# A change to a kernel

A Trainium2 kernel in raw Bass. Each change is traced through the code before it is run; then its result is given, and at the end why.

## The inputs

The reference program's inputs, by name, type and shape:

~~~text
x: float32 [2, 192, 64, 64]
L0_conv_w_qkv: float32 [576, 192]
L0_conv_b_qkv: float32 [576]
L0_conv_w_dw: float32 [576, 1, 3, 3]
L0_conv_b_dw: float32 [576]
L0_conv_w_proj: float32 [192, 192]
L0_conv_b_proj: float32 [192]
L0_conv_temperature: float32 [4, 1, 1]
L1_conv_ln_w: float32 [192]
L1_conv_ln_b: float32 [192]
L1_conv_Wq: float32 [192, 192]
L1_conv_Wk: float32 [192, 192]
L1_conv_Wv: float32 [192, 192]
L1_conv_w1: float32 [1]
L1_conv_w2: float32 [1]
~~~

## The kernel

This version passes the check below. Parts that the changes do not touch are left out, as marked.

~~~python
from contextlib import ExitStack
import concourse.bass as bass
from concourse import mybir
F32 = mybir.dt.float32
F16 = mybir.dt.float16
F32R = mybir.dt.float32r
ALU = mybir.AluOpType
ACT = mybir.ActivationFunctionType
AX_X = mybir.AxisListType.X
B, C, HH, WW = 2, 192, 64, 64
N = HH * WW
HEADS, HD = 4, 48
CT, CP = 2, 96
P = 128
HALF = 64
KR = HALF + HD
CH = 512
NCH = N // CH
KT = N // P
NB = 1024
NBL = N // NB
ROWS = CH // WW
TAPS = 9
PW = WW + 2
SPLIT = 256.0
ROOT = 16.0
SAFE = 60.0
REST = P - 2 * HD
TAIL = HD - REST
MOVES = 16 * (4 + 4 + 2 + 4)
TILES_PAIR = 3
PR = 4
PAIRS = B * HEADS // 2
CONV_OPS = 2 * TAPS
SUM_M = 32
USE_FIRST = 8 + 2 + 8 + 8
USE_EVEN = 8 + 2 + 8
USE_ODD = 8 + 2 + 8 + 8
USE_PAIR = USE_EVEN + USE_ODD
def group_norm_and_store(nc, x, consts, z_dram):
    with ExitStack() as ctx:
        def sb(name, shape, dt=F32):
            return ctx.enter_context(nc.sbuf_tensor(name, shape, dt))
        def sem(name):
            return ctx.enter_context(nc.semaphore(name))
        NT = B * CT
# ... lines 47 to 56 left out
        ps = ctx.enter_context(nc.psum_tensor("gn_ps", [P, 2, CH], F32))
# ... lines 58 to 66 left out
        with nc.Block() as block:
            @block.sync
            def _(sp):
                for i in range(NT):
                    sp.dma_start(xin[:, i, :], x[i // CT, (i % CT) * CP:(i % CT + 1) * CP, :]).then_inc(x_in[i], 16)
                    if i == 0:
                        sp.dma_start(group[:, :], consts["group"]).then_inc(group_in, 16)
                for i in range(NT):
                    sp.wait_ge(z_made, i + 1)
                    sp.dma_start(z_dram[i // CT, (i % CT) * CP:(i % CT + 1) * CP, :], xin[:, i, :]).then_inc(z_out, 16)
                sp.wait_ge(z_out, 16 * NT)
            @block.gpsimd
            def _(pool):
                pool.memset(half[:, :], -0.5).then_inc(powed, 1)
                pool.wait_ge(powed, 1)
                pool.wait_ge(pow_asked, 1)
                pool.tensor_tensor(y[:, :], var[:, :], half[:, :], ALU.pow).then_inc(powed, 1)
            @block.tensor
            def _(pe):
                pe.wait_ge(group_in, 16)
                for k, src in enumerate((mean, var)):
                    pe.wait_ge(asked, k + 1)
                    pe.matmul(ps[0:CP, k, 0:NT], group[:, :], src[:, :], start=True, stop=True).then_inc(summed, 1)
            @block.vector
            def _(dve):
                n = [0]
                def link(ins):
                    n[0] += 1
                    ins.then_inc(vec, 1)
                    dve.wait_ge(vec, n[0])
# ... lines 97 to 107 left out
                link(dve.tensor_tensor(dev[:, :], dev[:, :], dev[:, :], ALU.mult))
                dve.tensor_tensor(var[:, :], mv[:, :, 1], dev[:, :], ALU.add).then_inc(asked, 1)
                dve.wait_ge(summed, 2)
                dve.wait_ge(asked, 2)
                dve.tensor_scalar(var[:, :], ps[0:CP, 1, 0:NT], 1e-5, None, ALU.add).then_inc(pow_asked, 1)
                dve.wait_ge(powed, 2)
                dve.wait_ge(pow_asked, 1)
# ... lines 115 to 120 left out
GAIN = 64.0
FARTHEST = 14.0
SPAN = 8192.0
REACH = 8
class Uses:
    def __init__(self, base):
        self.base, self.n = base, 0
    def next(self):
        self.n += 1
        return self.base + self.n - 1, (self.n - 1) % 2
def layer0(nc, z_dram, w_qkv, vecs, temperature, consts, ss_dram, rn_dram, den_dram, o_dram):
    with ExitStack() as ctx:
        def sb(name, shape, dt=F32):
            return ctx.enter_context(nc.sbuf_tensor(name, shape, dt))
        def psum(name, shape):
            return ctx.enter_context(nc.psum_tensor(name, shape, F32))
        def sem(name):
            return ctx.enter_context(nc.semaphore(name))
        ZS = 4
# ... lines 140 to 208 left out
        STEPS = NBL * KT
        NCONST = 3
        with nc.Block() as block:
            @block.sync
            def _(sp):
# ... lines 214 to 216 left out
                def load_w(slot, tile):
                    sp.dma_start(w[:, slot, :, :].rearrange("p c (h o) -> p c h o", h=2)[:, :, :, 0:HD],
                                 w_qkv[tile]).then_inc(w_in[slot], 16)
                    for h in range(2):
                        sp.dma_start(vec[h * HALF:h * HALF + HD, slot, :], vecs[tile, h]).then_inc(w_in[slot], 16)
                def load_z(chunks, tile, batch, taken):
                    for c in chunks:
                        if taken is not None:
                            sp.wait_ge(help_full, taken + c % ZS)
                        sp.dma_start(z[:, c % ZS, :, :],
                                     z_dram[batch, :, c * CH:(c + 1) * CH].rearrange("(t p) n -> p t n", p=CP)
                                     ).then_inc(z_in[c % ZS], 16)
                def denominators(g, j):
                    at = NBL * g + j
                    sp.wait_ge(acc_free, at + 3)
                    sp.dma_start(den_dram[bass.ds(g, 1), j * NB:(j + 1) * NB].rearrange("o (h n) -> (o h) n", h=2),
                                 acc_s[HD::HALF, :]).then_inc(den_out, 16)
                    sp.wait_ge(den_out, 16 * (at + 1))
                    for h in range(2):
                        sp.dma_start(rden[h * HALF:h * HALF + HD, :],
                                     den_dram[bass.ds(g, 1), j * NB + h * CH:j * NB + (h + 1) * CH].partition_broadcast(HD)
                                     ).then_inc(den_in, 16)
                def store_block(g, j):
                    sp.wait_ge(o_op, NBL * g + j + 2)
                    for h in range(2):
                        sp.dma_start(o_dram[g, :, j * NB + h * CH:j * NB + (h + 1) * CH],
                                     o_s[h * HALF:h * HALF + HD, j % 2, :]).then_inc(o_out, 16)
                    sp.wait_ge(o_out, 32 * (NBL * g + j + 1))
                    sp.sem_inc(o_stored, 1)
                def sums_out(free_needed, k):
                    sp.wait_ge(help_free, free_needed)
                    for q in range(2):
                        for h in range(2):
                            sp.dma_start(ss_dram[h:h + 1, q * N // 2:(q + 1) * N // 2].rearrange("o (c n) -> (o c) n", c=4),
                                         ss[h * (SUM_M - 1)::SUM_M, q, :]).then_inc(ss_out, 16)
                    sp.wait_ge(ss_out, 64 * k + 64)
                    sp.dma_start(nrm[:, :, :], ss_dram.rearrange("h (p t) -> p h t", p=P)).then_inc(ss_in, 16)
                def norms_out(k):
                    sp.wait_ge(norm_op, 5 * k + 5)
                    sp.dma_start(rn_dram.rearrange("h (p t) -> p h t", p=P), nry[:, :, :]).then_inc(rn_out, 16)
                    sp.wait_ge(rn_out, 16 * k + 16)
                    for h in range(2):
                        sp.dma_start(sq[h * HALF:h * HALF + HD, :],
                                     rn_dram[h:h + 1, :].partition_broadcast(HD)).then_inc(rn_in, 16)
# ... lines 261 to 346 left out
                def prepare(k, convs):
                    pool.wait_ge(conv_op, CONV_OPS * convs)
                    for c in range(4):
                        cols = slice(c * NB, (c + 1) * NB)
                        pool.tensor_tensor(sq[:, cols], qk[:, cols], qk[:, cols], ALU.mult).then_inc(sq_done, 1)
                    pool.wait_ge(norm_asked, k + 1)
                    pool.tensor_tensor(nry[:, :, :], nrm[:, :, :], mhalf[:, :, :], ALU.pow).then_inc(powed, 1)
                    for c in range(4):
                        pool.wait_ge(unit_op, 8 * k + 2 * c + 2)
                        pool.tensor_tensor(lo[:, c % 2, :], u[:, :], hi[:, c % 2, :], ALU.subtract).then_inc(lo_done, 1)
# ... lines 357 to 360 left out
                def pair(i, last):
                    prepare(2 * i + 1, 3 * i + 3)
                    if not last:
                        prepare(2 * i + 2, 3 * i + 4)
# ... lines 365 to 368 left out
            def _(act):
                def head(slot, g):
                    act.wait_ge(cur_set, g + 1)
                    for a in range(STEPS):
                        act.wait_ge(scores, 2 * (STEPS * g + a) + 2)
                        if a >= PR or not isinstance(g, int) or g > 0:
                            act.wait_ge(pv_done, STEPS * g + a - PR + 1)
                        act.activation(prob[:, a % PR, :], ps_s[:, a % 2, :], ACT.Exp,
                                       bias=cur[:, slot:slot + 1], scale=1.0 / SPLIT).then_inc(exped, 1)
                act.sem_inc(exped, 2)
                head(0, 0)
# ... lines 380 to 384 left out
            def _(pe):
                def project(slot, tile, c, use):
                    n, bank = use
                    helper_free(n)
                    pe.wait_ge(z_in[c % ZS], 16 * (2 * tile + c // ZS + 1))
                    for t in range(CT):
                        ins = pe.matmul(ps_h[0:KR, bank, :], w[:, slot, t, 0:KR], z[:, c % ZS, t, :],
                                        start=(t == 0), stop=(t == CT - 1))
                    ins.then_inc(help_full, 1)
                def helper_free(n):
                    if not isinstance(n, int) or n >= 2:
                        pe.wait_ge(help_free, n - 1)
                def sums(q, k, use):
                    n, bank = use
                    helper_free(n)
                    pe.wait_ge(sq_done, 4 * k + 2 * q + 2)
                    for c in range(4):
                        ins = pe.matmul(ps_h[c * SUM_M:(c + 1) * SUM_M, bank, :], ones_blk[0:KR, HALF - SUM_M + 1:HALF + 1],
                                        sq[:, (4 * q + c) * CH:(4 * q + c + 1) * CH], start=True, stop=True)
                    ins.then_inc(help_full, 1)
                def transpose_v(q, use):
                    n, bank = use
                    helper_free(n)
                    for m4 in range(4):
                        m = q * 4 + m4
                        ins = pe.transpose(ps_h[:, bank, m4 * P:m4 * P + KR], vv[:, m * P:(m + 1) * P], ident[0:KR, 0:KR])
                    ins.then_inc(help_full, 1)
# ... lines 412 to 443 left out
                    def weigh(a):
                        j, m = a // KT, a % KT
                        pe.wait_ge(exped, STEPS * g + a + 3)
                        if m == 0:
                            pe.wait_ge(acc_free, NBL * g + j + 1)
                        for h in range(2):
                            ins = pe.matmul(ps_a[h * HALF:(h + 1) * HALF, j % 2, :], vt[:, slot, m, :],
                                            prob[:, a % PR, h * CH:(h + 1) * CH], start=(m == 0), stop=(m == KT - 1))
                        ins.then_inc(pv_done, 1)
# ... lines 453 to 464 left out
                def even(i):
                    def prep(j, m, uses):
                        if j == 0 and m in range(3, 19, 2):
                            if m == 3:
                                pe.wait_ge(w_in[2], 48 * (i + 1))
                            project(2, 3 * i + 2, (m - 3) // 2, uses.next())
                        if j == 1 and m in (18, 22):
                            sums((m - 18) // 4, 2 * i + 1, uses.next())
                        if j == 3 and m in range(16, 32, 2):
                            transpose_v((m - 16) // 2, uses.next())
                    head(0, 2 * i, USE_FIRST + i * USE_PAIR, prep)
# ... lines 476 to 502 left out
            def _(dve):
                def full(n):
                    dve.wait_ge(help_full, n + 1)
                def evac_project(slot, c, use):
                    n, bank = use
                    full(n)
                    rows = slice(1 + c * ROWS, 1 + (c + 1) * ROWS)
                    dve.tensor_scalar(pad[:, rows, 1:WW + 1], ps_h[0:KR, bank, :].rearrange("p (r c) -> p r c", c=WW),
                                      vec[0:KR, slot, 0:1], None, ALU.add).then_inc(help_free, 1)
                def conv(slot, dst, tiles, n_free, first=0, end=CONV_OPS):
                    dve.wait_ge(help_free, n_free)
# ... lines 514 to 527 left out
                def evac_sums(q, use):
                    n, bank = use
                    full(n)
                    dve.tensor_copy(ss[:, q, :], ps_h[:, bank, :]).then_inc(help_free, 1)
                def norms_ask(k):
                    dve.wait_ge(ss_in, 16 * k + 16)
                    if not (isinstance(k, int) and k == 0):
                        dve.wait_ge(rn_out, 16 * k)
                    dve.tensor_scalar(nrm[:, :, :], nrm[:, :, :], 1e-24, None, ALU.max).then_inc(norm_asked, 1)
                def norms(k):
                    dve.wait_ge(norm_asked, k + 1)
# ... lines 539 to 545 left out
                    dve.scalar_tensor_tensor(out=nry[:, :, :], in0=nrt[:, :, :], scalar=1.5, in1=nry[:, :, :],
                                             op0=ALU.add, op1=ALU.mult).then_inc(norm_op, 1)
                    dve.wait_ge(norm_op, 5 * k + 3)
                    for h in range(2):
                        dve.tensor_scalar(nry[:, h, :], nry[:, h, :], cura[:, h:h + 1], None, ALU.mult).then_inc(norm_op, 1)
                def split(k, chunks=range(4)):
                    dve.wait_ge(rn_in, 32 * k + 32)
# ... lines 553 to 566 left out
                def evac_vt(slot, q, use):
                    n, bank = use
                    full(n)
                    dve.tensor_copy(vt[:, slot, q * 4:(q + 1) * 4, 0:HD],
                                    ps_h[:, bank, :].rearrange("p (m d) -> p m d", d=P)[:, :, slot * HALF:slot * HALF + HD]
                                    ).then_inc(help_free, 1)
                def set_cur(slot, g):
                    dve.wait_ge(vstep, 4)
                    if not (isinstance(g, int) and g == 0):
                        dve.wait_ge(exped, STEPS * (g - 1) + 3)
                    dve.tensor_copy(cur[:, slot:slot + 1], tabs[:, bass.ds(g, 1)]).then_inc(cur_set, 1)
                def copy_acc(g, j):
                    dve.wait_ge(pv_done, STEPS * g + KT * (j + 1))
                    dve.wait_ge(o_op, NBL * g + j + 1)
                    dve.tensor_copy(acc_s[:, :], ps_a[:, j % 2, :]).then_inc(acc_free, 1)
                def finish(g, j):
                    at = NBL * g + j
                    dve.wait_ge(acc_free, at + 3)
                    dve.wait_ge(den_in, 32 * (at + 1))
                    dve.reciprocal(rden[:, :], rden[:, :]).then_inc(den_over, 1)
                    dve.wait_ge(den_over, at + 1)
                    dve.wait_ge(o_stored, at + 1)
                    dve.tensor_tensor(o_s[:, j % 2, :], acc_s[:, :], rden[:, :], ALU.mult).then_inc(o_op, 1)
                dve.sem_inc(acc_free, 2)
                dve.sem_inc(o_op, 1)
                dve.wait_ge(const_in, 16 * NCONST)
                dve.tensor_scalar(tabs[:, :], temp[:, :], -1.0, None, ALU.mult).then_inc(vstep, 1)
                dve.wait_ge(vstep, 1)
                dve.tensor_tensor(tabs[:, :], tabs[:, :], temp[:, :], ALU.max).then_inc(vstep, 1)
                dve.wait_ge(vstep, 2)
                dve.tensor_scalar(root[:, :], tabs[:, :], 1e-30, None, ALU.max).then_inc(root_asked, 1)
                dve.tensor_scalar(tabs[:, :], tabs[:, :], -1.0, SAFE, ALU.mult, ALU.add).then_inc(vstep, 1)
                dve.wait_ge(vstep, 3)
                dve.tensor_scalar(tabs[:, :], tabs[:, :], 0.0, None, ALU.min).then_inc(vstep, 1)
                set_cur(0, 0)
                dve.memset(u[:, :], 0.0).then_inc(vstep, 1)
                dve.wait_ge(vstep, 5)
                dve.wait_ge(rooted, 1)
                dve.tensor_scalar(alpha[:, :, 1], root[:, :], ROOT, None, ALU.mult)
                dve.reciprocal(root[:, :], root[:, :]).then_inc(vstep, 1)
                dve.wait_ge(vstep, 6)
                dve.scalar_tensor_tensor(out=alpha[:, :, 0], in0=temp[:, :], scalar=SPLIT / ROOT, in1=root[:, :],
# ... lines 609 to 706 left out
def layer1(nc, x, o_dram, weights, consts, m_dram, r_dram, res_dram, q_dram, out):
    with ExitStack() as ctx:
        def sb(name, shape, dt=F32, scope=None):
            return (scope or ctx).enter_context(nc.sbuf_tensor(name, shape, dt))
        def psum(name, shape):
            return ctx.enter_context(nc.psum_tensor(name, shape, F32))
        def sem(name):
            return ctx.enter_context(nc.semaphore(name))
        QB = 1024
        NQ = N // QB
        RB = KT
        GR = 4
        NG = KT // GR
        PRO = 8 * 3 + 16
        USE = PRO + RB * NQ
        MX, CO = NQ + 3, 6
        KC = KT // NQ
        HIGH_ACT = (2, 3)
        RT = 2 * C // P
        QT = 4
        MORE = C - P
        gp = sb("gp", [P, CT, N])
        g = gp[0:CP, :, :]
        prob = [gp[:, s, :] for s in range(2)]
        vb = sb("vb", [P, N])
        rn = sb("rn", [P, N])
        sqr = [vb, rn]
        v_hl = sb("v_hl", [P, KT, 2 * C], F16)
        wq = sb("wq", [CP, CT, C])
# ... lines 736 to 741 left out
        mix = sb("mix", [P, 8])
        mtmp = sb("mtmp", [P, 2])
# ... lines 744 to 753 left out
        neg = sb("neg", [P, NQ, QB])
        nbias = sb("nbias", [P, 2, NQ])
        nbmin = sb("nbmin", [P, 2])
        sums = sb("sums", [P, 2, NQ])
        fac = sb("fac", [P, 2, NQ])
        part = sb("part", [P, NQ])
        total = sb("total", [P, 1])
        coef = sb("coef", [P, 2, NQ])
        m1 = sb("m1", [P, 2])
        inv = sb("inv", [P, 2])
        back = sb("back", [P, 2])
# ... lines 765 to 771 left out
        top = sb("top", [P, 4])
# ... lines 773 to 824 left out
        mx_op = sem("mx_op")
        fac_made = sem("fac_made")
        relued = sem("relued")
        exped = sem("exped1")
        squared = sem("squared")
        c_op = sem("c_op")
# ... lines 831 to 837 left out
        w_done = sem("w_done")
        ob_lo_made = sem("ob_lo_made")
        ob_made = sem("ob_made")
# ... lines 841 to 843 left out
        NCONST = 9
        STAT, TOK, LN = 8, 4, 4 * NCH
        FUSE = 2
        with nc.Block() as block:
            @block.sync
            def _(sp):
                for dst, src in ((wp, weights["wp"]), (wq, weights["wq"]), (wk, weights["wk"]), (wv, weights["wv"])):
                    sp.dma_start(dst[:, :, :], src).then_inc(const_in, 16)
                sp.dma_start(pvec[:, :, :], weights["pvec"]).then_inc(const_in, 16)
                sp.dma_start(mixw[:, :], weights["mix"].partition_broadcast(P)).then_inc(const_in, 16)
                sp.dma_start(group[:, :], consts["group"]).then_inc(const_in, 16)
                sp.dma_start(meanm[:, :], consts["mean"]).then_inc(const_in, 16)
                sp.dma_start(ident[:, :], consts["ident"]).then_inc(const_in, 16)
                def image(b):
# ... lines 858 to 880 left out
                    def place_k(c):
                        cols = slice(c * CH, (c + 1) * CH)
                        s = c % 2
                        sp.wait_ge(xh_made, NCH * b + c + 1)
                        for tile, to, part, t, frm, n in ((0, 0, 0, 0, 0, 96), (0, 96, 0, 1, 0, 32), (1, 0, 0, 1, 32, 64),
                                                          (1, 64, 1, 1, 32, 64), (2, 0, 1, 0, 0, 96), (2, 96, 1, 1, 0, 32)):
                            if (tile, to) == (1, 64):
                                sp.wait_ge(xl_made, NCH * b + c + 1)
                            sp.dma_start(kst[to:to + n, tile, cols], xs[frm:frm + n, s, part, t, :]).then_inc(k_in[s], 16)
                    def store_q(c):
                        cols = slice(c * CH, (c + 1) * CH)
                        s = c % 2
                        sp.wait_ge(ql_made, NCH * b + c + 1)
                        for part in range(2):
                            r0 = 2 * P * part
                            sp.dma_start(q_dram[r0:r0 + C, cols].rearrange("(t p) n -> p t n", p=CP),
                                         qst[:, s, part, :, :]).then_inc(q_out[s], 16)
                            sp.dma_start(q_dram[r0 + C:r0 + 2 * P, cols],
                                         qst[CP - MORE:CP, s, part, 1, :]).then_inc(q_out[s], 16)
                    for c in range(NCH):
                        place_k(c)
# ... lines 902 to 905 left out
                    for s in range(2):
                        sp.wait_ge(q_out[s], 4 * 16 * NCH // 2 * (b + 1))
                    def load_q(row, s):
                        sp.wait_ge(s_full, b * USE + PRO + NQ * (row - 1))
                        sp.dma_start(qs[:, s, :, :], q_dram[:, bass.ds(row * P, P)].rearrange("(t p) n -> p t n", p=P)
                                     ).then_inc(qs_in[s], 16)
                    def load_res(row, s, first=False):
                        if not first:
                            sp.wait_ge(ot_made, RB * b + row - 1)
                        sp.dma_start(res[:, s, :, :], res_dram[b, :, bass.ds(row * P, P)].rearrange("(t p) n -> p t n", p=CP)
                                     ).then_inc(res_in[s], 16)
                    def store(row, s):
                        sp.wait_ge(ot_made, RB * b + row + 1)
                        sp.dma_start(out[b, :, bass.ds(row * P, P)].rearrange("(t p) n -> p t n", p=CP),
                                     ot[:, s, :, :]).then_inc(ot_out[s], 16)
                    def turn_chunk(row, s, c, first=False):
                        cols = slice(c * QB, (c + 1) * QB)
                        if not first:
                            sp.wait_ge(w_done, NG * (RB * b + row - 2) + 2 * c + 2)
                        sp.wait_ge(hi_made[c], RB * b + row + 1)
                        sp.dma_start_transpose(at_hi[:, s, c * KC:(c + 1) * KC, :], p_hi[:, cols]).then_inc(turned[c], 16)
                        sp.wait_ge(lo_made, NQ * (RB * b + row) + c + 1)
                        sp.dma_start_transpose(at_lo[:, s, c * KC:(c + 1) * KC, :], p_lo[:, cols]).then_inc(turned[c], 16)
                    def slot(t, s, first=False, more_q=True):
                        for c in range(NQ):
                            turn_chunk(t, s, c, first and t < 2 and b == 0)
                            if c == 0:
                                if more_q:
                                    load_q(t + 2, s)
                                if not first:
                                    store(t - 2, s)
                                load_res(t, s, first and b == 0)
                    for s in range(2):
                        sp.wait_ge(k_in[s], 6 * 16 * NCH // 2 * (b + 1))
                    load_q(0, 0)
                    load_q(1, 1)
                    slot(0, 0, True)
                    slot(1, 1, True)
                    for t in range(2, RB):
                        slot(t, t % 2, more_q=t < RB - 2)
                    for row in (RB - 2, RB - 1):
                        store(row, row % 2)
                    for s in range(2):
                        sp.wait_ge(ot_out[s], 16 * RB // 2 * (b + 1))
                for b in range(B):
                    image(b)
            @block.gpsimd
            def _(pool):
                pool.memset(spread[:, :], 1.0)
                pool.memset(mhalf[:, :], -0.5).then_inc(powed, 1)
                pool.wait_ge(powed, 1)
                pool.wait_ge(pow_asked, 1)
                pool.tensor_tensor(mix[:, 6:7], mix[:, 5:6], mhalf[:, 0:1], ALU.pow).then_inc(powed, 1)
                for b in range(B):
                    pool.wait_ge(pow_asked, 2 * b + 2)
                    pool.tensor_tensor(gst[:, 3, :], gst[:, 2, :], mhalf[0:CP, 0:CT], ALU.pow).then_inc(powed, 1)
                    pool.wait_ge(g_made, CT * b + CT)
                    for c in range(NCH):
                        cols = slice(c * CH, (c + 1) * CH)
                        pool.tensor_tensor(xg[:, :, cols], xg[:, :, cols], g[:, :, cols], ALU.add).then_inc(xg_made, 1)
                    pool.wait_ge(pow_asked, 2 * b + 3)
                    pool.tensor_tensor(ty[:, :], tv[:, :], mhalf[:, :], ALU.pow).then_inc(powed, 1)
# ... lines 968 to 971 left out
                    def split(row, s, first=False):
                        for c in range(NQ):
                            cols = slice(c * QB, (c + 1) * QB)
                            if c not in HIGH_ACT:
                                pool.wait_ge(p_made, NQ * (RB * b + row) + c + 1)
                                if not first:
                                    pool.wait_ge(turned[c], 32 * (RB * b + row))
                                pool.tensor_copy(p_hi[:, cols], prob[s][:, cols]).then_inc(hi_made[c], 1)
                            pool.wait_ge(hi_made[c], RB * b + row + 1)
                            if c == 2:
                                pool.wait_ge(p_made, NQ * (RB * b + row) + NQ)
                            pool.tensor_tensor(p_lo[:, cols], prob[s][:, cols], p_hi[:, cols], ALU.subtract).then_inc(lo_made, 1)
# ... lines 984 to 986 left out
            def _(act):
                act.wait_ge(const_in, 16 * NCONST)
                act.activation(mix[:, 0:2], mixw[:, :], ACT.Exp).then_inc(mix_exp, 1)
                for b in range(B):
                    for c in range(NCH):
# ... lines 992 to 995 left out
                    def high_x(c):
                        act.wait_ge(ln_op, LN * b + 4 * c + 4)
                        if c >= 2:
                            act.wait_ge(k_in[c % 2], 6 * 16 * (NCH // 2 * b + c // 2))
                        act.activation(xs[:, c % 2, 0, :, :], g[:, :, c * CH:(c + 1) * CH], ACT.Copy).then_inc(xh_made, 1)
                    def high_qv(c):
                        u = 24 + 2 * c
                        act.wait_ge(s_full, b * USE + u + 1)
                        if c >= 2:
                            act.wait_ge(q_out[c % 2], 4 * 16 * (NCH // 2 * b + c // 2))
                        act.activation(qst[:, c % 2, 0, :, :], ps_s[0:CP, u % 2, :].rearrange("p (t n) -> p t n", t=CT),
                                       ACT.Copy).then_inc(ph_made, 1)
                        u += 1
                        act.wait_ge(s_full, b * USE + u + 1)
                        act.activation(v_hl[:, 4 * c:4 * c + 4, 0:C], ps_s[:, u % 2, :].rearrange("p (m d) -> p m d", m=4)[:, :, 0:C],
                                       ACT.Copy).then_inc(ph_made, 1)
                    for c in range(NCH):
                        high_x(c)
                        if c >= 2:
                            high_qv(c - 2)
                    high_qv(NCH - 2)
                    high_qv(NCH - 1)
                    def relu(row, s, c, first=False):
                        cols = slice(c * QB, (c + 1) * QB)
                        act.wait_ge(mx_op, MX * (RB * b + row) + c + 1)
                        if not first:
                            act.wait_ge(p_made, NQ * (RB * b + row - 2) + c + 1)
                        act.activation(sqr[s][:, cols], neg[:, c, :], ACT.Relu, scale=top[:, 3:4]).then_inc(relued, 1)
                    def square(row, s, c):
                        cols = slice(c * QB, (c + 1) * QB)
                        act.wait_ge(relued, NQ * (RB * b + row) + c + 1)
                        act.activation(sqr[s][:, cols], sqr[s][:, cols], ACT.Square, scale=inv[:, s:s + 1]).then_inc(squared, 1)
                    def exp_piece(row, s, c, first=False):
                        act.wait_ge(mx_op, MX * (RB * b + row) + c + 1)
                        if not first:
                            act.wait_ge(lo_made, NQ * (RB * b + row - 2) + c + 1)
                        act.activation(prob[s][:, c * QB:(c + 1) * QB], neg[:, c, :], ACT.Exp,
                                       bias=nbias[:, s, c:c + 1], scale=-1.0,
                                       accum_out=sums[:, s, c:c + 1]).then_inc(exped, 1)
                    def factors(row, s):
                        act.wait_ge(mx_op, MX * (RB * b + row) + MX)
                        act.activation(fac[:, s, :], nbias[:, s, :], ACT.Exp,
                                       bias=nbmin[:, s:s + 1], scale=-1.0).then_inc(fac_made, 1)
                    def high(row, s, c, first=False):
                        cols = slice(c * QB, (c + 1) * QB)
                        act.wait_ge(p_made, NQ * (RB * b + row) + c + 1)
                        if not first:
                            act.wait_ge(turned[c], 32 * (RB * b + row))
                        act.activation(p_hi[:, cols], prob[s][:, cols], ACT.Copy).then_inc(hi_made[c], 1)
                    def slot(t, s, new=True, first=False, older=False, late=False):
                        exp_piece(t, s, NQ - 1, older)
                        factors(t, s)
                        square(t, s, 0)
                        if not isinstance(t, int) or t > 0:
                            high(t - 1, 1 - s, 3, late)
                        if new:
                            relu(t + 1, 1 - s, 0, first)
                            exp_piece(t + 1, 1 - s, 0, first)
                        square(t, s, 1)
                        if new:
                            relu(t + 1, 1 - s, 1, first)
                            exp_piece(t + 1, 1 - s, 1, first)
                        square(t, s, 2)
                        if new:
                            relu(t + 1, 1 - s, 2, first)
                            exp_piece(t + 1, 1 - s, 2, first)
                        square(t, s, 3)
                        high(t, s, 2, older and t == 0)
                        if new:
                            relu(t + 1, 1 - s, 3, first)
# ... lines 1066 to 1079 left out
            def _(pe):
# ... lines 1081 to 1086 left out
                for b in range(B):
                    n = [0]
                    def pair_free():
                        n[0] += 1
                        pe.wait_ge(s_free, b * PRO + n[0])
                        return (n[0] - 1) % 2
# ... lines 1093 to 1165 left out
                    def weigh_group(row, s, u, first=False):
                        if u == 0 and not first:
                            pe.wait_ge(ob_made, RB * b + row - 1)
                        if u % 2 == 0:
                            pe.wait_ge(turned[u // 2], 32 * (RB * b + row + 1))
                        for m in range(GR):
                            kt = u * GR + m
                            for t, (a, wide) in enumerate(((at_hi, 2 * C), (at_lo, C))):
                                ins = pe.matmul(ps_o[:, s * CH:s * CH + wide], a[:, s, kt, :], v_hl[:, kt, 0:wide],
                                                start=(kt == 0 and t == 0), stop=(kt == KT - 1 and t == 1))
                        ins.then_inc(w_done, 1)
                    def turn_output(row, s, first=False):
                        if not first:
                            pe.wait_ge(ot_made, RB * b + row - 1)
                        pe.wait_ge(ob_made, RB * b + row + 1)
                        for t in range(CT):
                            ins = pe.transpose(ps_t[0:CP, s, t * P:(t + 1) * P], ob[:, t * CP:(t + 1) * CP], ident[:, :])
                        ins.then_inc(t_full, 1)
                    def slot(t, s, j, new=True, out=True, first=False):
                        for u in range(NG):
                            if new:
                                score_half(t + 1, 1 - s, j, u)
                            if u == 2 and out:
                                turn_output(t - 2, s, first)
                            weigh_group(t - 1, 1 - s, u, first)
# ... lines 1191 to 1207 left out
            def _(dve):
# ... lines 1209 to 1211 left out
                def mix_step(ins):
                    m[0] += 1
                    ins.then_inc(mix_op, 1)
                    dve.wait_ge(mix_op, m[0])
# ... lines 1216 to 1218 left out
                mix_step(dve.tensor_scalar(mix[:, 4:6], mix[:, 0:2], mix[:, 3:4], None, ALU.mult))
                dve.tensor_scalar(mix[:, 5:6], mix[:, 5:6], 1e-30, None, ALU.max).then_inc(pow_asked, 1)
                dve.wait_ge(pow_asked, 1)
                dve.wait_ge(powed, 2)
# ... lines 1223 to 1230 left out
                k = [0]
                def reach_step(ins):
                    k[0] += 1
                    ins.then_inc(reach_op, 1)
                    dve.wait_ge(reach_op, k[0])
# ... lines 1236 to 1239 left out
                for i, matrix in enumerate((wv, wqk)):
                    reach_step(dve.scalar_tensor_tensor(out=g[:, :, i * C:(i + 1) * C], in0=matrix[:, :, :], scalar=-1.0,
                                                        in1=matrix[:, :, :], op0=ALU.mult, op1=ALU.max))
                for t in range(CT):
                    reach_step(dve.tensor_scalar(g[:, t, 0:2 * C], g[:, t, 0:2 * C], reach[:, t, 2:3], None, ALU.mult))
                    reach_step(dve.tensor_scalar(g[:, t, 2 * C:2 * C + CP], ident[0:CP, 0:CP], reach[:, t, 2:3], None, ALU.mult))
                def fit_weights():
                    dve.wait_ge(reach_full, 1)
                    dve.tensor_scalar(lift[:, :, 0:1], reach[:, :, 2:3], 1e-30, 1.0 / SPAN, ALU.max, ALU.mult)
                    dve.tensor_copy(rrow[:, :], ps_t[:, 1, HALF:HALF + C])
                    reach_step(dve.tensor_scalar(scale_v[:, :], ps_t[0:CP, 0, 0:C], 1e-30, C / SPAN, ALU.max, ALU.mult))
                    dve.reciprocal(lift[:, :, 1:2], lift[:, :, 0:1])
                    dve.reciprocal(scale_v[:, :], scale_v[:, :])
                    reach_step(dve.tensor_tensor(krow[:, :], rrow[:, :], ps_t[:, 0, C:2 * C], ALU.mult))
                    reach_step(dve.tensor_reduce(top[:, 0:1], krow[:, :], AX_X, ALU.max))
                    reach_step(dve.tensor_scalar(top[:, 1:2], top[:, 0:1], 1e-30, 1.0 / SPAN, ALU.max, ALU.mult))
                    dve.reciprocal(top[:, 2:3], top[:, 1:2])
                    reach_step(dve.tensor_scalar(top[:, 3:4], mix[:, 7:8], -GAIN, None, ALU.mult))
                    dve.scalar_tensor_tensor(out=mix[:, 6:7], in0=mix[:, 6:7], scalar=-1.0 / SPAN, in1=top[:, 1:2],
                                             op0=ALU.mult, op1=ALU.mult)
                    for t in range(CT):
                        dve.tensor_scalar(pvec[:, t, 1:3], pvec[:, t, 1:3], lift[:, t, 1:2], None, ALU.mult)
                    reach_step(dve.tensor_scalar(rrow[:, :], rrow[:, :], top[:, 2:3], None, ALU.mult))
                    for t in range(CT):
                        dve.scalar_tensor_tensor(out=wqk[:, t, :], in0=wqk[:, t, :], scalar=lift[:, t, 0:1], in1=rrow[0:CP, :],
                                                 op0=ALU.mult, op1=ALU.mult)
                        dve.scalar_tensor_tensor(out=wv[:, t, :], in0=wv[:, t, :], scalar=lift[:, t, 0:1], in1=scale_v[:, :],
                                                 op0=ALU.mult, op1=ALU.mult)
                        ins = dve.tensor_scalar(unscale[:, t:t + 1], ps_t[0:CP, 1, t * 8:t * 8 + 1], 1e-30, C / SPAN,
                                                ALU.max, ALU.mult)
                    ins.then_inc(wqk_set, 1)
                    dve.wait_ge(wqk_set, 1)
                for b in range(B):
                    n = [0]
                    st = [(STAT + NCH) * b]
                    def full():
                        n[0] += 1
                        dve.wait_ge(s_full, b * USE + n[0])
                        return (n[0] - 1) % 2
                    def stat_step(ins):
                        st[0] += 1
                        ins.then_inc(stat, 1)
                        dve.wait_ge(stat, st[0])
# ... lines 1283 to 1304 left out
                    dve.wait_ge(f_full, 1 + FUSE * b + 2)
                    dve.tensor_scalar(gst[:, 2, :], ps_o[0:CP, 8:8 + CT], 1e-5, None, ALU.add).then_inc(pow_asked, 1)
                    dve.wait_ge(pow_asked, 2 * b + 2)
                    dve.wait_ge(powed, 2 * b + 3)
# ... lines 1309 to 1311 left out
                    dve.scalar_tensor_tensor(out=gst[:, 3, :], in0=gst[:, 4, :], scalar=1.5, in1=gst[:, 3, :],
                                             op0=ALU.add, op1=ALU.mult).then_inc(g_ready, 1)
                    dve.wait_ge(g_ready, b + 1)
                    for t in range(CT):
# ... lines 1316 to 1333 left out
                    if b:
                        dve.wait_ge(r_out, 16 * b)
                    dve.tensor_scalar(tv[:, :], tv[:, :], 1e-5, None, ALU.add).then_inc(pow_asked, 1)
                    dve.wait_ge(pow_asked, 2 * b + 3)
                    dve.wait_ge(powed, 2 * b + 4)
# ... lines 1339 to 1343 left out
                    dve.scalar_tensor_tensor(out=ty[:, :], in0=tt[:, :], scalar=1.5, in1=ty[:, :],
                                             op0=ALU.add, op1=ALU.mult).then_inc(tok, 2)
                    dve.wait_ge(r_in, 16 * b + 16)
                    def low_qv(c):
                        i = full()
                        dve.wait_ge(ph_made, 2 * (NCH * b + c) + 1)
                        dve.tensor_tensor(qst[:, c % 2, 1, :, :], ps_s[0:CP, i, :].rearrange("p (t n) -> p t n", t=CT),
                                          qst[:, c % 2, 0, :, :], ALU.subtract).then_inc(ql_made, 1)
                        dve.wait_ge(ql_made, NCH * b + c + 1)
                        dve.sem_inc(s_free, 1)
                        i = full()
                        dve.wait_ge(ph_made, 2 * (NCH * b + c) + 2)
                        dve.tensor_tensor(v_hl[:, 4 * c:4 * c + 4, C:2 * C], ps_s[:, i, :].rearrange("p (m d) -> p m d", m=4)[:, :, 0:C],
                                          v_hl[:, 4 * c:4 * c + 4, 0:C], ALU.subtract).then_inc(s_free, 1)
                    for c in range(NCH):
# ... lines 1359 to 1362 left out
                        for t in range(CT):
                            dve.wait_ge(ln_op, LN * b + 4 * c + 1 + t)
                            dve.tensor_scalar(g[:, t, cols], g[:, t, cols], pvec[:, t, 2:3], None, ALU.add).then_inc(ln_op, 1)
                        if c >= 2:
                            low_qv(c - 2)
                    low_qv(NCH - 2)
                    low_qv(NCH - 1)
                    def maximum(row, s, c, first=False):
                        at = MX * (RB * b + row)
                        dve.wait_ge(s_full, b * USE + PRO + NQ * row + c + 1)
                        if not first:
                            dve.wait_ge(exped, NQ * (RB * b + row - 1) + c + 1)
                        dve.tensor_scalar(neg[:, c, :], ps_s[:, c % 2, :], mix[:, 6:7], None, ALU.mult, ALU.min,
                                          accum_out=nbias[:, s, c:c + 1]).then_inc(mx_op, 1)
                        dve.wait_ge(mx_op, at + c + 1)
                        dve.sem_inc(s_taken, 1)
                        if c == NQ - 1:
                            dve.tensor_reduce(nbmin[:, s:s + 1], nbias[:, s, :], AX_X, ALU.min).then_inc(mx_op, 1)
                            dve.wait_ge(mx_op, at + NQ + 1)
                            dve.tensor_scalar(m1[:, s:s + 1], nbmin[:, s:s + 1], mix[:, 7:8], -1.0, ALU.mult, ALU.min).then_inc(mx_op, 1)
                            dve.wait_ge(mx_op, at + NQ + 2)
                            dve.reciprocal(inv[:, s:s + 1], m1[:, s:s + 1]).then_inc(mx_op, 1)
                    def coefficients(row, s):
                        at = CO * (RB * b + row)
                        dve.wait_ge(fac_made, RB * b + row + 1)
                        dve.tensor_tensor(part[:, :], fac[:, s, :], sums[:, s, :], ALU.mult).then_inc(c_op, 1)
                        dve.wait_ge(c_op, at + 1)
                        dve.tensor_reduce(total[:, :], part[:, :], AX_X, ALU.add).then_inc(c_op, 1)
                        dve.scalar_tensor_tensor(out=back[:, s:s + 1], in0=m1[:, s:s + 1], scalar=1.0 / (GAIN * GAIN),
                                                 in1=m1[:, s:s + 1], op0=ALU.mult, op1=ALU.mult).then_inc(c_op, 1)
                        dve.wait_ge(c_op, at + 3)
                        dve.tensor_tensor(total[:, :], total[:, :], back[:, s:s + 1], ALU.mult).then_inc(c_op, 1)
                        dve.wait_ge(c_op, at + 4)
                        dve.reciprocal(total[:, :], total[:, :]).then_inc(c_op, 1)
                        dve.wait_ge(c_op, at + 5)
                        dve.tensor_scalar(coef[:, s, :], fac[:, s, :], total[:, 0:1], mix[:, 4:5], ALU.mult, ALU.mult).then_inc(c_op, 1)
                        dve.wait_ge(c_op, at + 6)
                    def combine(row, s, c):
                        cols = slice(c * QB, (c + 1) * QB)
                        dve.wait_ge(squared, NQ * (RB * b + row) + c + 1)
                        dve.scalar_tensor_tensor(out=prob[s][:, cols], in0=prob[s][:, cols], scalar=coef[:, s, c:c + 1],
                                                 in1=sqr[s][:, cols], op0=ALU.mult, op1=ALU.add).then_inc(p_made, 1)
                    def copy_output(row, s):
                        dve.wait_ge(w_done, NG * (RB * b + row) + NG)
                        dve.tensor_scalar(ob_lo[:, :], ps_o[:, s * CH + C:s * CH + 2 * C], back[:, s:s + 1], None,
                                          ALU.mult).then_inc(ob_lo_made, 1)
                        dve.wait_ge(ob_lo_made, RB * b + row + 1)
                        dve.scalar_tensor_tensor(out=ob[:, :], in0=ps_o[:, s * CH:s * CH + C], scalar=back[:, s:s + 1],
                                                 in1=ob_lo[:, :], op0=ALU.mult, op1=ALU.add).then_inc(ob_made, 1)
                    def add_output(row, s, j):
                        dve.wait_ge(t_full, RB * b + row + 1)
                        dve.wait_ge(res_in[s], 16 * (RB // 2 * b + j + 1))
                        if b or not isinstance(j, int) or j > 0:
                            dve.wait_ge(ot_out[s], 16 * (RB // 2 * b + j))
                        for t in range(CT):
                            ins = dve.scalar_tensor_tensor(out=ot[:, s, t, :], in0=ps_t[0:CP, s, t * P:(t + 1) * P],
                                                           scalar=unscale[:, t:t + 1], in1=res[:, s, t, :],
                                                           op0=ALU.mult, op1=ALU.add)
                        ins.then_inc(ot_made, 1)
                    def slot(t, s, j, new=True, out=True, old=True):
                        if old:
                            combine(t - 1, 1 - s, 3)
                        if out:
                            copy_output(t - 2, s)
                        if new:
                            maximum(t + 1, 1 - s, 0)
                        coefficients(t, s)
                        combine(t, s, 0)
                        if new:
                            maximum(t + 1, 1 - s, 1)
                        combine(t, s, 1)
                        if out:
                            add_output(t - 2, s, j)
                        if new:
                            maximum(t + 1, 1 - s, 2)
                        combine(t, s, 2)
                        if new:
                            maximum(t + 1, 1 - s, 3)
# ... lines 1441 to 1455 left out
TILE_BLOCKS = [(0, 4), (8, 9), (1, 5), (2, 6), (10, 11), (3, 7)]
def build(nc, a, out):
    consts = {k: a[k] for k in ("group", "mean", "ident", "ones_blk")}
    z_dram = nc.dram_tensor("z_scratch", [B, C, N], F32, kind="Internal").ap()
    ss_dram = nc.dram_tensor("ss_scratch", [2, N], F32, kind="Internal").ap()
    rn_dram = nc.dram_tensor("rn_scratch", [2, N], F32, kind="Internal").ap()
    den_dram = nc.dram_tensor("den_scratch", [B * HEADS, N], F32, kind="Internal").ap()
    o_dram = nc.dram_tensor("o_scratch", [B * HEADS, HD, N], F32, kind="Internal").ap()
    m_dram = nc.dram_tensor("m_scratch", [1, N], F32, kind="Internal").ap()
    r_dram = nc.dram_tensor("r_scratch", [1, N], F32, kind="Internal").ap()
    res_dram = nc.dram_tensor("res_scratch", [B, C, N], F32, kind="Internal").ap()
    q_dram = nc.dram_tensor("q_scratch", [4 * P, N], F16, kind="Internal").ap()
# ... lines 1468 to 1472 left out
def kernel(x, L0_conv_w_qkv, L0_conv_b_qkv, L0_conv_w_dw, L0_conv_b_dw, L0_conv_w_proj, L0_conv_b_proj,
# ... lines 1474 to 1478 left out
    def by_tile(w):
        t = np.asarray(w).reshape(12, HD, -1)[order].reshape(6, 2, HD, -1)
        return np.concatenate([t, t])
    def transposed(w):
        return np.ascontiguousarray(np.asarray(w).T.reshape(CT, CP, -1).transpose(1, 0, 2))
    def by_output(w):
        return np.asarray(w).reshape(CT, CP, -1).transpose(1, 0, 2)
    def channels(v):
        return np.asarray(v).reshape(CT, CP).T
# ... lines 1488 to 1512 left out
    for name, value in inputs.items():
        value = np.ascontiguousarray(value)
        arrays[f"in_{name}"] = value
        aps[name] = nc.dram_tensor(f"in_{name}", value.shape, mybir.dt.from_np(value.dtype), kind="ExternalInput").ap()
    out = nc.dram_tensor("out", [B, C, N], F32, kind="ExternalOutput").ap()
# ... lines 1518 to 1521 left out
~~~

## The check

Each version is built for the chip and then run in the instruction-level simulator with its race detector on. The run must end, and the outputs must be finite and agree with the reference within bounds. A version can fail by a data race, a semaphore race, a deadlock, NaN or inf, wrong values, a read of memory that it has not written, or a refusal by the build. The simulator fills memory that was never written with NaN and refuses most reads of bytes that still belong to an earlier tile. The race detector takes semaphore waits and drains, with what follows from them, as order. Queue order serves between TensorE's matmuls and transposes, except in the row-tile case below; on another engine it does not order a compute instruction's write after an earlier compute instruction's read, whatever the distance. It also counts as data races, when nothing orders them, two engines on one PSUM bank and 32-partition quadrant, reads included; two matmuls from different row tiles of one tiling mode into one bank and quadrant; and two Pool instructions in which different Q7 cores both read or both write the same 16 partitions, the cores being counted from each operand's start partition. A wait on an engine's compute instruction covers its earlier compute instructions. Most reads of SBUF or PSUM bytes last written under another tensor's name are refused, padding included.

## Change 1, to the kernel above

~~~diff
--- before.py
+++ after.py
@@ -719,7 +719,7 @@
         NG = KT // GR
         PRO = 8 * 3 + 16
         USE = PRO + RB * NQ
-        MX, CO = NQ + 3, 6
+        MX, CO = NQ + 4, 3
         KC = KT // NQ
         HIGH_ACT = (2, 3)
         RT = 2 * C // P
@@ -928,10 +928,10 @@
                         sp.dma_start_transpose(at_lo[:, s, c * KC:(c + 1) * KC, :], p_lo[:, cols]).then_inc(turned[c], 16)
                     def slot(t, s, first=False, more_q=True):
                         for c in range(NQ):
+                            if c == NQ - 1 and more_q:
+                                load_q(t + 3, 1 - s)
                             turn_chunk(t, s, c, first and t < 2 and b == 0)
                             if c == 0:
-                                if more_q:
-                                    load_q(t + 2, s)
                                 if not first:
                                     store(t - 2, s)
                                 load_res(t, s, first and b == 0)
@@ -939,10 +939,11 @@
                         sp.wait_ge(k_in[s], 6 * 16 * NCH // 2 * (b + 1))
                     load_q(0, 0)
                     load_q(1, 1)
+                    load_q(2, 0)
                     slot(0, 0, True)
                     slot(1, 1, True)
                     for t in range(2, RB):
-                        slot(t, t % 2, more_q=t < RB - 2)
+                        slot(t, t % 2, more_q=t < RB - 3)
                     for row in (RB - 2, RB - 1):
                         store(row, row % 2)
                     for s in range(2):
@@ -1020,7 +1021,7 @@
                         act.wait_ge(mx_op, MX * (RB * b + row) + c + 1)
                         if not first:
                             act.wait_ge(p_made, NQ * (RB * b + row - 2) + c + 1)
-                        act.activation(sqr[s][:, cols], neg[:, c, :], ACT.Relu, scale=top[:, 3:4]).then_inc(relued, 1)
+                        act.activation(sqr[s][:, cols], neg[:, c, :], ACT.Relu, scale=-1.0).then_inc(relued, 1)
                     def square(row, s, c):
                         cols = slice(c * QB, (c + 1) * QB)
                         act.wait_ge(relued, NQ * (RB * b + row) + c + 1)
@@ -1033,7 +1034,7 @@
                                        bias=nbias[:, s, c:c + 1], scale=-1.0,
                                        accum_out=sums[:, s, c:c + 1]).then_inc(exped, 1)
                     def factors(row, s):
-                        act.wait_ge(mx_op, MX * (RB * b + row) + MX)
+                        act.wait_ge(mx_op, MX * (RB * b + row) + NQ + 3)
                         act.activation(fac[:, s, :], nbias[:, s, :], ACT.Exp,
                                        bias=nbmin[:, s:s + 1], scale=-1.0).then_inc(fac_made, 1)
                     def high(row, s, c, first=False):
@@ -1254,7 +1255,8 @@
                     reach_step(dve.tensor_reduce(top[:, 0:1], krow[:, :], AX_X, ALU.max))
                     reach_step(dve.tensor_scalar(top[:, 1:2], top[:, 0:1], 1e-30, 1.0 / SPAN, ALU.max, ALU.mult))
                     dve.reciprocal(top[:, 2:3], top[:, 1:2])
-                    reach_step(dve.tensor_scalar(top[:, 3:4], mix[:, 7:8], -GAIN, None, ALU.mult))
+                    reach_step(dve.tensor_scalar(mtmp[:, 0:1], mix[:, 7:8], -GAIN, None, ALU.mult))
+                    reach_step(dve.reciprocal(top[:, 3:4], mtmp[:, 0:1]))
                     dve.scalar_tensor_tensor(out=mix[:, 6:7], in0=mix[:, 6:7], scalar=-1.0 / SPAN, in1=top[:, 1:2],
                                              op0=ALU.mult, op1=ALU.mult)
                     for t in range(CT):
@@ -1379,24 +1381,22 @@
                         if c == NQ - 1:
                             dve.tensor_reduce(nbmin[:, s:s + 1], nbias[:, s, :], AX_X, ALU.min).then_inc(mx_op, 1)
                             dve.wait_ge(mx_op, at + NQ + 1)
-                            dve.tensor_scalar(m1[:, s:s + 1], nbmin[:, s:s + 1], mix[:, 7:8], -1.0, ALU.mult, ALU.min).then_inc(mx_op, 1)
+                            dve.tensor_scalar(m1[:, s:s + 1], nbmin[:, s:s + 1], 1.0 / GAIN, top[:, 3:4], ALU.mult, ALU.min).then_inc(mx_op, 1)
                             dve.wait_ge(mx_op, at + NQ + 2)
                             dve.reciprocal(inv[:, s:s + 1], m1[:, s:s + 1]).then_inc(mx_op, 1)
+                            dve.scalar_tensor_tensor(out=back[:, s:s + 1], in0=m1[:, s:s + 1], scalar=mix[:, 5:6],
+                                                     in1=m1[:, s:s + 1], op0=ALU.mult, op1=ALU.mult).then_inc(mx_op, 1)
                     def coefficients(row, s):
                         at = CO * (RB * b + row)
                         dve.wait_ge(fac_made, RB * b + row + 1)
-                        dve.tensor_tensor(part[:, :], fac[:, s, :], sums[:, s, :], ALU.mult).then_inc(c_op, 1)
+                        dve.wait_ge(mx_op, MX * (RB * b + row) + MX)
+                        dve.scalar_tensor_tensor(out=part[:, :], in0=fac[:, s, :], scalar=back[:, s:s + 1], in1=sums[:, s, :],
+                                                 op0=ALU.mult, op1=ALU.mult, accum_out=total[:, :]).then_inc(c_op, 1)
                         dve.wait_ge(c_op, at + 1)
-                        dve.tensor_reduce(total[:, :], part[:, :], AX_X, ALU.add).then_inc(c_op, 1)
-                        dve.scalar_tensor_tensor(out=back[:, s:s + 1], in0=m1[:, s:s + 1], scalar=1.0 / (GAIN * GAIN),
-                                                 in1=m1[:, s:s + 1], op0=ALU.mult, op1=ALU.mult).then_inc(c_op, 1)
+                        dve.reciprocal(total[:, :], total[:, :]).then_inc(c_op, 1)
+                        dve.wait_ge(c_op, at + 2)
+                        dve.tensor_scalar(coef[:, s, :], fac[:, s, :], total[:, 0:1], mix[:, 4:5], ALU.mult, ALU.mult).then_inc(c_op, 1)
                         dve.wait_ge(c_op, at + 3)
-                        dve.tensor_tensor(total[:, :], total[:, :], back[:, s:s + 1], ALU.mult).then_inc(c_op, 1)
-                        dve.wait_ge(c_op, at + 4)
-                        dve.reciprocal(total[:, :], total[:, :]).then_inc(c_op, 1)
-                        dve.wait_ge(c_op, at + 5)
-                        dve.tensor_scalar(coef[:, s, :], fac[:, s, :], total[:, 0:1], mix[:, 4:5], ALU.mult, ALU.mult).then_inc(c_op, 1)
-                        dve.wait_ge(c_op, at + 6)
                     def combine(row, s, c):
                         cols = slice(c * QB, (c + 1) * QB)
                         dve.wait_ge(squared, NQ * (RB * b + row) + c + 1)
~~~

### Trace

1. The hunks in order.
 - `MX, CO = NQ + 4, 3`: counts per row on `mx_op` and `c_op`.
 - SP `slot`: `load_q(t + 3, 1 - s)` before chunk 3 replaces `load_q(t + 2, s)` after chunk 0. It touches `qs`, `qs_in` and `q_dram`.
 - SP prologue: `load_q(2, 0)` added, `more_q=t < RB - 3`.
 - ACT `relu`: scale becomes -1.0; `sqr`, `relued`.
 - ACT `factors`: waits for `NQ + 3` in the row.
 - DVE `fit_weights`: `top[:, 3:4]` becomes a reciprocal taken through `mtmp`.
 - DVE `maximum`: new `m1`, and `back` is now written here.
 - DVE `coefficients`: six operations become three, with `accum_out=total`.

2. Constants: N = 4096, QB = 1024, NQ = 4, RB = KT = 32, MX = 8, CO = 3. Increments of `mx_op` per row: four from `neg`, then `nbmin`, `m1`, `inv`, `back`, which is 8. Row 0 ends at 8, row 10 starts at 80, and row 31 of image 0 ends at 256. `maximum` waits at `at + c + 1`, `at + 5` and `at + 6`. `factors` waits for 7 in the row, the `inv` increment, and `coefficients` for 8. Increments of `c_op`: three, waited for as `at + 1`, `at + 2`, `at + 3`. All counts agree. Does `square` still see `inv`? On ACT `factors(t, s)` stands before `square(t, s, 0)`, and its wait of 7 covers `inv`.

3. Is every query row loaded once, into the right slot? The prologue loads 0, 1, 2. Then t = 0 loads 3 into slot 1, t = 1 loads 4 into slot 0, and t = 28 loads 31 into slot 1; t = 29 loads nothing. Rows 0..31 are covered, with slot equal to row parity. The guard in `load_q(row, s)` is `s_full >= b * USE + PRO + NQ * (row - 1)`. For row 3 that means rows 0 and 1 are scored, and row 1 was the last user of slot 1. For row 31 it means rows 0..30 are done, and row 29 held slot 1. The overwrite is ordered.

4. Can the moved load stop SP in a cycle? In SP slot t it waits for the scores of row t+1, made by PE in its slot t. Those need `turned` for row t-1, issued in SP slot t-1, and free score banks, which come from DVE `maximum(t + 1, ...)`. DVE slot t before its last `maximum` runs `combine(t, 2)` and `add_output(t - 2)`. The latter needs `res_in`, issued in SP slot t-2, and `ot_out`, from a store in an earlier slot. ACT `high(t, s, 2)` waits for `turned[2]` of row t-1 only. None of these needs chunk 3 of SP slot t. At the start, `load_q(2, 0)` waits for row 0's scores; the printed waits for those need only loads already issued and `maximum(0, ...)`. The PE `score` lines are partly left out, but the printed part shows no return to SP. Closed.

5. New operands. `top[:, 3:4]` is written by `reach_step(dve.reciprocal(top[:, 3:4], mtmp[:, 0:1]))`; the `reach_step` before it waits for `mtmp`. `mtmp` is an existing `[P, 2]` buffer. The pointer operands `top[:, 3:4]`, `back[:, s:s + 1]` and `mix[:, 5:6]` are fp32 `[P, 1]`, which the Trainium skill allows as Vector scalar operands. `mix[:, 5:6]` is written before `pow_asked`. Whether the accumulator of this instruction adds is not shown by the printed lines; `total` would need a sum. No finding rests on it.

6. Algebra. Call w = `mix5` and r = `mix7`; the line forming `mix7` is left out, and r² = w is what the new formula requires. Old: the squared branch is (64·r·relu/m1)², and the output factor is m1²/64². New m1 is the old m1 divided by 64·r. The square gives relu²/m1², and `back` is m1²·w. The product is w·relu², against r²·relu² before. The softmax part is divided by `back` through `total` and multiplied by it again in `copy_output`. This balances only when both uses see the `back` of the same row. With the `mix5` clamp at 1e-30, r would be 1e-15 and m1 about -1.6e13; its square stays finite in fp32.

7. Same-engine ordering in the new DVE code. `inv` and `back` both read `m1` and write different bytes, so no wait is needed between them. `coefficients` waits for `MX * (RB * b + row) + MX` before reading `back`. `total` is written, waited for at `at + 1`, inverted in place, waited for at `at + 2`, and read; `at + 3` closes the row. The next row's writes to `part` and `total` come after that wait. No race here.

8. How long must `back[:, s]` live? It has two columns, selected by row parity. The last reader of row r is `copy_output(r, s)`: `scalar`-style use of `back[:, s:s + 1]` for both `ob_lo` and `ob`. In DVE `slot(t, s, j)` the call is `copy_output(t - 2, s)`, so row r is copied out in slot r + 2. Which row's value is there? The removed writer was in `coefficients(t, s)`, which stands after `copy_output(t - 2, s)` in the same slot. Row r + 2 therefore replaced the column just after row r's last use.

9. The new writer is in `maximum` at `c == NQ - 1`. `slot(t)` ends with `maximum(t + 1, 1 - s, 3)`. By hand:
 - Slot 3 (s = 1) ends with `maximum(4, 0, 3)`, writing `back[:, 0]` for row 4.
 - Slot 4 (s = 0) begins with `combine(3, 1, 3)` and then `copy_output(2, 0)`, which reads `back[:, 0]`.
 - The value read is row 4's, while row 2's probabilities were formed with row 2's `m1` and `back`.

 A middle trip: slot 15 writes row 16's column 0, and slot 16 copies row 14 with it. Near the end, slot 30 writes row 31's column 1, and slot 31 copies row 29 with it. Only rows 30 and 31 have no later row of their parity in that image.

10. Is it a race instead? Writer and reader are both DVE. `coefficients(2, 0)` read the column and ended in a `c_op` wait, so the early write is ordered after that read. The write for row 4 is ordered before `copy_output(2, 0)` by `dve.wait_ge(mx_op, MX * (RB * b + row) + MX)` or, failing that, by the producer chain: row 4's `back` is finished only when `mx_op` reaches 40, and `copy_output(2, 0)` comes before `coefficients(4, 0)`, so that wait has not yet run.

11. Correction to step 10: the `mx_op` wait stands after `copy_output` and cannot be the closing line. `combine(3, 1, 3)` lies between and waits for `squared` of row 3 only, so no printed line is a clear semaphore wait on the row 4 write before this read. The Trainium skill's VectorE page states that the DRAIN does not make a same-engine read after write safe without a semaphore, though it also says one intervening DVE op removed the staleness in measurement. A detector report on this pair is therefore possible. In data terms the old row's value is meant and the new row's is in place; nothing restores it.

12. Does the value differ? `m1` is `min(nbmin / 64, top3)`, per partition and row. If every row's maximum lies under the clamp, `m1` and `back` are the same for all rows and the error vanishes. Otherwise each output is scaled by (m1 of r+2 / m1 of r)², commonly tens of percent across different tokens. The input scale is not printed.

13. Weighing. Counts, query slots, operands and progress close. The fault is the lifetime of `back`: two columns no longer suffice, so rows 0 to 29 of each image are scaled by the value of a row two later. The forecast is finite but wrong output, with a race report on the same bytes as second choice, and a pass only if the clamp dominates everywhere.

Verdict before the run: it gives wrong values (chance of passing: 14 in 100).

### Result

The version failed with a data race.

~~~text
RaceCondition: Single-core race (core 0)
READ(back) without proper synchronization with prior op WRITE(back) which is DVE instruction #902, but this READ is only synchronized with DVE instructions through #900.
Prior Instruction I-17493 : DVE TensorScalarPtr out=[dt.float32@back_set:[[2, 128], [1, 1]]] in=[dt.float32@m1_set:[[2, 128], [1, 1]], dt.float32@mix_set+5:[[8, 128], [1, 1]], dt.float32@m1_set:[[2, 128], [1, 1]]] op0=AluOpType.mult reverse0=False op1=AluOpType.mult reverse1=False apply_transpose=False is_tensor_scalar_addr=False is_scalar_tensor_tensor=True is_tensor_tensor_scan=False negate_second_output=False  update:S[mx_op]++1
Current Instruction I-17497 : DVE TensorScalarPtr wait:S[w_done]>=8 out=[dt.float32@ob_lo_set:[[192, 128], [1, 192]]] in=[dt.float32@ps_o1_set+192:[[1024, 128], [1, 192]], dt.float32@back_set:[[2, 128], [1, 1]]] op0=AluOpType.mult reverse0=False op1=AluOpType.bypass reverse1=False apply_transpose=False is_tensor_scalar_addr=False is_scalar_tensor_tensor=False is_tensor_tensor_scan=False negate_second_output=False  update:S[ob_lo_made]++1
~~~

## Trying a fix

Steps 9 and 11 found it: the READ is I-17497, row 0's `ob_lo` (`w_done` >= 8); the WRITE is #902, I-17493, row 2's `back`; waits reach only #900. A wait alone would leave row 2's value. The early column needs a copy for output, made in `coefficients`.

~~~diff
--- before.py
+++ after.py
@@ -720,5 +720,5 @@
         PRO = 8 * 3 + 16
         USE = PRO + RB * NQ
-        MX, CO = NQ + 4, 3
+        MX, CO = NQ + 4, 4
         KC = KT // NQ
         HIGH_ACT = (2, 3)
@@ -762,5 +762,5 @@
         m1 = sb("m1", [P, 2])
         inv = sb("inv", [P, 2])
-        back = sb("back", [P, 2])
+        back = sb("back", [P, 4])
         reach = sb("reach", [CP, CT, 4])
         scale_v = sb("scale_v", [CP, C])
@@ -1394,8 +1394,9 @@
                                                  op0=ALU.mult, op1=ALU.mult, accum_out=total[:, :]).then_inc(c_op, 1)
                         dve.wait_ge(c_op, at + 1)
+                        dve.tensor_copy(back[:, 2 + s:3 + s], back[:, s:s + 1]).then_inc(c_op, 1)
                         dve.reciprocal(total[:, :], total[:, :]).then_inc(c_op, 1)
-                        dve.wait_ge(c_op, at + 2)
+                        dve.wait_ge(c_op, at + 3)
                         dve.tensor_scalar(coef[:, s, :], fac[:, s, :], total[:, 0:1], mix[:, 4:5], ALU.mult, ALU.mult).then_inc(c_op, 1)
-                        dve.wait_ge(c_op, at + 3)
+                        dve.wait_ge(c_op, at + 4)
                     def combine(row, s, c):
                         cols = slice(c * QB, (c + 1) * QB)
@@ -1405,8 +1406,8 @@
                     def copy_output(row, s):
                         dve.wait_ge(w_done, NG * (RB * b + row) + NG)
-                        dve.tensor_scalar(ob_lo[:, :], ps_o[:, s * CH + C:s * CH + 2 * C], back[:, s:s + 1], None,
+                        dve.tensor_scalar(ob_lo[:, :], ps_o[:, s * CH + C:s * CH + 2 * C], back[:, 2 + s:3 + s], None,
                                           ALU.mult).then_inc(ob_lo_made, 1)
                         dve.wait_ge(ob_lo_made, RB * b + row + 1)
-                        dve.scalar_tensor_tensor(out=ob[:, :], in0=ps_o[:, s * CH:s * CH + C], scalar=back[:, s:s + 1],
+                        dve.scalar_tensor_tensor(out=ob[:, :], in0=ps_o[:, s * CH:s * CH + C], scalar=back[:, 2 + s:3 + s],
                                                  in1=ob_lo[:, :], op0=ALU.mult, op1=ALU.add).then_inc(ob_made, 1)
                     def add_output(row, s, j):
~~~

The output column is rewritten only in `coefficients(t, s)`, after `copy_output(t - 2, s)`; the `at + 1` wait covers both of that call's reads. The copy is waited for at `at + 3`, before row t + 2 can replace the early column. `CO` becomes 4, matching four increments. `back` grows by eight bytes per partition. A remaining doubt is whether `accum_out=total` sums when both operators multiply, which the race may have hidden. Chance of passing: 80 in 100.

The patched version passed the check.

The run confirms that the race is gone and that values agree within bounds, so the doubt about `accum_out=total` did not come true here; the patched version was not run on a chip. The patch cures the fault: output reads a column written after the older row's copy. It keeps the early `back` and gives up one more VectorE operation and eight bytes per partition. No other printed buffer needs the same mending. No hunk was run alone.

## Why change 1 failed

The check takes semaphore waits and drains, with what follows from them, as order; the message applies that to a read after a write on one engine. Before change 1, `back` was written in `coefficients(t, s)` after `copy_output(t - 2, s)`, and the later `c_op` waits covered the write before any copy.

By the Trainium skill's PSUM page the VectorE queue is strict FIFO. A `combine` intervenes, and in the measurement that step 11 cites one intervening operation removed the staleness, so a chip would most likely read row 2's factor: wrong wherever `m1` differs between the rows. Not run.

The trace in hindsight. Step 13 went wrong by ranking "race report on the same bytes as second choice". Steps 8, 9 and 11 had the overwrite and the missing wait, but step 11 called the report only "possible". The check takes waits and drains as order, and the printed path from `maximum(2, 0, 3)` to `copy_output(0, 0)` holds only the `squared` and `w_done` waits. The wrong values, by step 12's own words, depended on unprinted inputs.

Step 11 also leaned on a chip measurement about an intervening operation, which does not bind the detector. Step 10's statement that the early write is ordered before the copy by the `MX` wait is false; step 11 corrected it. Step 9 traced rows 4 and 2, while the first pair is rows 2 and 0.

Step 3 miscounts: the guard for row 31 is `NQ * 30`, so rows 0 to 29 are scored, which still covers row 29. The "tens of percent" in step 12 had no support. In the patched version the early column is still replaced by a later row, but the output no longer reads it.

To carry over. When a write of a parity-indexed buffer moves earlier in a software pipeline, check that the last reader of the older row still precedes it and is ordered before it. Then look for a wait or a drain that covers that write before its next read, even on the same VectorE queue; a wait on a later compute instruction of that engine covers it too. A missing wait is met by the race check before any comparison of values.
